# Gated delta-rule linear attention with a 32-expert routed feed-forward layer

A Trainium2 kernel in raw Bass, and a series of changes to it. Each change is traced through the code, then its result is given.

The kernel gives each engine its own instruction stream and orders the streams by hand with semaphores. A setup loop over `B` = 8 batches normalises `x` and computes router logits. After it, `steps` walks `SEQS` = 64 head-and-batch sequences as a two-stage pipeline in which the front half of sequence `nf` runs beside the chunk recurrence of `nk` = `nf - 1`. Buffers such as `KQ`, `MQ`, `VS` and `SG` exist twice and alternate by parity, while the eight PSUM banks are shared, so `hold` waits keep writers and readers of a tile, and any two engines on one bank, apart. A last phase runs 32 experts with double-buffered views of `XT`, then adds, gates and stores the result. `stand` only raises a `passed` counter after a wait.

## The inputs

The reference program's inputs, by name, type and shape:

~~~text
L0_attn_x: float32 [8, 512, 256]
L0_attn_Wq: float32 [1024, 256]
L0_attn_Wk: float32 [1024, 256]
L0_attn_Wv: float32 [1024, 256]
L0_attn_wq_conv: float32 [1024, 1, 4]
L0_attn_wk_conv: float32 [1024, 1, 4]
L0_attn_wv_conv: float32 [1024, 1, 4]
L0_attn_Wfa: float32 [128, 256]
L0_attn_Wfb: float32 [1024, 128]
L0_attn_Wb: float32 [8, 256]
L0_attn_Wga: float32 [128, 256]
L0_attn_Wgb: float32 [1024, 128]
L0_attn_A_log: float32 [8]
L0_attn_dt_bias: float32 [8, 128]
L0_attn_o_norm_w: float32 [128]
L0_attn_Wo: float32 [256, 1024]
L0_ffn_w_router: float32 [256, 32]
L0_ffn_w_gate: float32 [32, 256, 256]
L0_ffn_w_up: float32 [32, 256, 256]
L0_ffn_w_down: float32 [32, 256, 256]
~~~

## The kernel

This version passes the check below. Parts that the changes do not touch are left out, as marked.

~~~python
import concourse.bass as bass
from concourse import mybir
from contextlib import ExitStack
F32 = mybir.dt.float32
I32 = mybir.dt.int32
U32 = mybir.dt.uint32
ALU = mybir.AluOpType
ACT = mybir.ActivationFunctionType
AX = mybir.AxisListType
B, T, HID = 8, 512, 256
H, D, TAPS = 8, 128, 4
E, F = 32, 256
TOK = B * T
P = 128
KH = HID // P
NC = T // P
NT = TOK // P
SEQS = B * H
CAP = -(-TOK * 5 // (4 * E))
SLOTS = E * CAP
CAPB = CAP - P
HALF = P // 2
Q = 32
NB = P // Q
EPS_QK, EPS_NORM, EPS_LN = 1e-6, 1e-5, 1e-5
Q_EPS = EPS_NORM * float(D) ** 2
W_Q, W_K, W_V, W_F, W_G = 0, KH * D, 2 * KH * D, 3 * KH * D, 3 * KH * D + D
W_CONV = W_G + D
W_DT = W_CONV + 3 * TAPS
W_A = W_DT + 1
W_COLS = W_A + 1
O_COLS = HID + 1
C_ID = 0
C_TRI = C_ID + P
C_ONE = C_TRI + P
C_ID32 = C_ONE + P
C_BLK = C_ID32 + Q
C_LOW = C_BLK + P
C_REV = C_LOW + 5 * Q
C_TOK = C_REV + E
C_COLS = C_TOK + NT
M_DIAG = 0
M_LEV = P
M_COLS = M_LEV + 5 * HALF
# ... lines 45 to 68 left out
class Signal:
    def __init__(self, ctx, nc, name, per):
        self.sem = ctx.enter_context(nc.semaphore(name))
        self.per = per
    def at(self, n, k):
        return n * self.per + k
def stand(eng, passed):
    eng.sem_inc(passed, 1)
def hold(eng, signal, n, k):
    value = signal.at(n, k)
    if isinstance(value, int) and value <= 0:
        return
    eng.wait_ge(signal.sem, value)
def build(nc, x, wpack, wopack, wsmall, wgate, wup, wdown, cst, msk, out, slots, ys):
    ctx = ExitStack()
    with ctx:
        def sb(name, shape, dt=F32):
            return ctx.enter_context(nc.sbuf_tensor(name, shape, dt))
        def bank(name):
            return ctx.enter_context(nc.psum_tensor(name, [P, 512], F32))
        def sig(name, per=1):
            return Signal(ctx, nc, name, per)
        C = sb("C", [P, C_COLS])
        M = sb("M", [P, M_COLS], I32)
        XN = sb("XN", [P, NT, HID])
        XT = sb("XT", [P, KH, TOK])
        ACC = sb("ACC", [P, NT, HID])
        FG = sb("FG", [P, 2, TOK])
        FA, GA = FG[:, 0, :], FG[:, 1, :]
        BETA = sb("BETA", [P, H, NT])
        ident = C[:, C_ID:C_ID + P]
        W = sb("W", [P, W_COLS])
        WO = sb("WO", [P, O_COLS])
        WOS = sb("WOS", [P, HID])
        NEGA = sb("NEGA", [P, 1])
        EXA = sb("EXA", [P, 1])
        Y = sb("Y", [P, 3, T])
        RAW = sb("RAW", [P, 2, T])
        SQ = Y[:, 0:2, :]
        GABS = sb("GABS", [P, T])
        GREL = sb("GREL", [P, T])
        GU = sb("GU", [P, T])
        GL = sb("GL", [P, T])
        DEC = GL
        TOT = GABS
        VR = GU
        KQ = [sb(f"KQ{p}", [P, 2, T]) for p in range(2)]
        MQ = [sb(f"MQ{p}", [P, NC, 2, P]) for p in range(2)]
        K5 = [sb(f"K5{p}", [P, NC, P]) for p in range(2)]
        K6 = [sb(f"K6{p}", [HALF, NC, HALF]) for p in range(2)]
        VS = [sb(f"VS{p}", [P, NC, P]) for p in range(2)]
        KST = [sb(f"KST{p}", [P, NC, P]) for p in range(2)]
        SG = [sb(f"SG{p}", [P, T]) for p in range(2)]
        AT = [sb(f"AT{p}", [P, NC]) for p in range(2)]
        ZK = [sb(f"ZK{p}", [P, 2 * NC]) for p in range(2)]
        CV = [sb(f"CV{p}", [P, NC]) for p in range(2)]
        RC = sb("RC", [P, NC])
        RI = sb("RI", [P, NC])
        EXPO = sb("EXPO", [P, 2 * NC])
        BI = sb("BI", [P, NC, Q])
        BT = sb("BT", [P, NC, Q])
        UU = sb("UU", [P, NC, Q])
# ... lines 131 to 133 left out
        PI = sb("PI", [P, NC, P])
        ST = [sb(f"ST{p}", [P, P]) for p in range(2)]
        RV = sb("RV", [P, P])
        DL = sb("DL", [P, P])
        OSQ = sb("OSQ", [P, P])
        GT = sb("GT", [P, P])
        FY = sb("FY", [P, NC])
        FR = sb("FR", [P, NC])
        WS = sb("WS", [P, KH, 2 * P + E + H])
        XS = KQ[0][:, :, :].rearrange("p a (b d) -> p (a b) d", d=HID)
        XC = KQ[1][:, :, :].rearrange("p a (b d) -> p (a b) d", d=HID)
        BST = sb("BST", [P, NC, 6])
        MV = sb("MV", [P, NC, 2])
        VE = sb("VE", [P, NC])
        RS = sb("RS", [P, NC])
        RL = VR[0:E + H, :]
        LG = RAW[:, :, :].rearrange("p a (b e) -> p (a b) e", e=E)
        R1 = KQ[0][:, :, :].rearrange("p a (b e) -> p (a b) e", e=E)
        R2 = Y[:, 0:2, :].rearrange("p a (b e) -> p (a b) e", e=E)
        ROW = sb("ROW", [P, 10, NT])
        SCI = sb("SCI", [P, NT], U32)
        GAI = sb("GAI", [P, NT], U32)
        PJ = [bank("PJ0"), bank("PJ1")]
        PL = [bank("PL0"), bank("PL1")]
        PR, PO, PV, PM = bank("PR"), bank("PO"), bank("PV"), bank("PM")
# ... lines 159 to 213 left out
        def head(n):
            return n // B if isinstance(n, int) else n >> 3
        def batch(n):
            return n % B if isinstance(n, int) else n & (B - 1)
        def steps(eng, step):
            step(0, 0, None, 1)
            step(1, 1, 0, 0)
            with eng.Fori(1, SEQS // 2) as i:
                n = 2 * i
                step(n, 0, n - 1, 1)
                step(n + 1, 1, n, 0)
            step(None, 0, SEQS - 1, 1)
        def halves(t, l, side):
            s = 1 << l
            if len(t.shape) == 3:
                return t.rearrange("p a (b u s) -> p a b u s", u=2, s=s)[:, :, :, side, :]
            return t.rearrange("p (b u s) -> p b u s", u=2, s=s)[:, :, side, :]
# ... lines 231 to 235 left out
        def totals(l, p):
            if l == 0:
                return DEC[:, :]
            if l == 7:
                return AT[p][:, :]
            return TOT[:, tot_at[l]:tot_at[l] + (T >> l)]
        xt_flat = XT[:, :, :].rearrange("p a t -> p (a t)")
        EW = [xt_flat[:, p * 1536:(p + 1) * 1536].rearrange("p (w k f) -> p w k f", w=3, k=KH) for p in range(2)]
        EX = [xt_flat[:, 3072 + p * 512:3072 + (p + 1) * 512].rearrange("p (a d) -> p a d", a=2) for p in range(2)]
        EXT = [xt_flat[:, 4096 + p * 320:4096 + p * 320 + KH * CAP].rearrange("p (k c) -> p k c", k=KH) for p in range(2)]
        EH = [xt_flat[:, 4736 + p * 320:4736 + p * 320 + KH * CAP].rearrange("p (k c) -> p k c", k=KH) for p in range(2)]
        ES = [xt_flat[:, 5376 + p * 320:5376 + p * 320 + KH * CAP].rearrange("p (k c) -> p k c", k=KH) for p in range(2)]
        EY = [xt_flat[:, 6016 + p * 512:6016 + (p + 1) * 512].rearrange("p (a d) -> p a d", a=2) for p in range(2)]
        YG = FG[:, :, :].rearrange("p a (t d) -> p (a t) d", d=HID)
        FX = [RAW, KQ[0]]
        FX = [t[:, :, :].rearrange("p a (b d) -> p (a b) d", d=HID) for t in FX]
        FO = [t[:, 0:2, :].rearrange("p a (b d) -> p (a b) d", d=HID) for t in (KQ[1], Y)]
        def build_experts_sp(sp):
            sp.wait_ge(proj.sem, proj.at(SEQS, 0))
            sp.wait_ge(s_sc.sem, 16 * NT)
            def load(i, p, first):
                e = 2 * i + p
                if not first:
                    sp.wait_ge(e_ym.sem, e_ym.at(e, 0) - 2)
                    stand(sp, passed["sp"])
                for m, w in enumerate((wgate, wup, wdown)):
                    sp.dma_start(EW[p][:, m, :, :], w[bass.ds(e, 1)].rearrange("a (k q) f -> q (a k) f", q=P)
                                 ).then_inc(e_w[p].sem, 16)
                if not first:
                    sp.wait_ge(e_tr.sem, e_tr.at(e, 0) - 1)
                    stand(sp, passed["sp"])
                sp.dma_start(EX[p][:, 0, :], slots[bass.ds(e * CAP, P), :]).then_inc(e_x[p].sem, 16)
                sp.dma_start(EX[p][0:CAPB, 1, :], slots[bass.ds(e * CAP + P, CAPB), :]).then_inc(e_x[p].sem, 16)
            load(0, 0, True)
            load(0, 1, True)
            with sp.Fori(1, E // 2) as i:
                load(i, 0, False)
                load(i, 1, False)
            xv = x.rearrange("(t p) d -> p t d", p=P)
            def final(i, p, first):
                b = 2 * i + p
                if not first:
                    sp.wait_ge(f_v.sem, f_v.at(b, 0) - 2)
                    stand(sp, passed["sp"])
                sp.dma_start(FX[p], xv[:, bass.ds(b * NC, NC), :]).then_inc(f_x[p].sem, 16)
            sp.wait_ge(acc.sem, acc.at(SEQS, 0))
            final(0, 0, True)
            final(0, 1, True)
            with sp.Fori(1, B // 2) as i:
                final(i, 0, False)
                final(i, 1, False)
        @block.sync
        def _(sp):
            sp.dma_start(C[:, :], cst).then_inc(s_cst.sem, 16)
            sp.dma_start(M[:, :], msk).then_inc(s_cst.sem, 16)
            sp.dma_start(WS[:, :, :], wsmall).then_inc(s_ws.sem, 16)
            sp.dma_start(W[:, :], wpack[0]).then_inc(w_ready.sem, 16)
            sp.dma_start(WO[:, :], wopack[0]).then_inc(wo_ready.sem, 16)
            xv = x.rearrange("(t p) d -> p t d", p=P)
            with sp.Fori(0, B) as b:
                sp.wait_ge(s_xc.sem, b * NC)
                stand(sp, passed["sp"])
                sp.dma_start(XS[:, :, :], xv[:, bass.ds(b * NC, NC), :]).then_inc(s_x.sem, 16)
            sp.wait_ge(s_zero.sem, 1)
            n0 = NT * P
            sp.dma_start(slots[0:n0, :].rearrange("(t p) d -> p t d", p=P), ACC[:, :, :]).then_inc(s_zd.sem, 16)
            sp.dma_start(slots[n0:SLOTS, :].rearrange("(t p) d -> p t d", p=P),
                         ACC[:, 0:(SLOTS - n0) // P, :]).then_inc(s_zd.sem, 16)
            with sp.Fori(1, H) as h:
                sp.wait_ge(proj.sem, proj.at(h * B, 0))
                stand(sp, passed["sp"])
                sp.wait_ge(conv.sem, conv.at(h * B, 0))
                stand(sp, passed["sp"])
                sp.wait_ge(dec.sem, dec.at(h * B, 0))
                stand(sp, passed["sp"])
                sp.dma_start(W[:, :], wpack[bass.ds(h, 1)].rearrange("a p w -> p (a w)")).then_inc(w_ready.sem, 16)
                sp.wait_ge(wos.sem, wos.at(h * B, 0))
                stand(sp, passed["sp"])
                sp.dma_start(WO[:, :], wopack[bass.ds(h, 1)].rearrange("a p w -> p (a w)")).then_inc(wo_ready.sem, 16)
            build_experts_sp(sp)
        @block.tensor
        def _(pe):
# ... lines 318 to 320 left out
            with pe.Fori(0, B) as b:
# ... lines 322 to 337 left out
                    last = mm(PL[1][:, :], WS[:, k, P:2 * P], rhs[k], start=k == 0, stop=k == KH - 1)
                last.then_inc(s_ga.sem, 1)
                pe.wait_ge(s_rls.sem, b)
                stand(pe, passed["pe"])
                for k in range(KH):
                    last = mm(PR[0:E + H, :], WS[:, k, 2 * P:2 * P + E + H], rhs[k], start=k == 0, stop=k == KH - 1)
                last.then_inc(s_rl.sem, 1)
                pe.wait_ge(s_rls.sem, b + 1)
                pe.wait_ge(s_lg.sem, b)
                pe.wait_ge(s_bt.sem, b)
                stand(pe, passed["pe"])
                for c in range(NC):
                    last = nc.tensor.transpose(PO[:, c * (E + H):(c + 1) * (E + H)], RL[:, c * P:(c + 1) * P],
                                               ident[0:E + H, 0:E + H])
                last.then_inc(s_rlt.sem, 1)
            pe.wait_ge(s_oh.sem, 1)
            oh = R2[:, :, :].rearrange("p t e -> p (t e)")
# ... lines 355 to 361 left out
            def step(nf, pf, nk, pk):
# ... lines 363 to 386 left out
                def inverse_v(l):
                    hold(pe, bnew, nk, l + 1)
                    if l == 0:
                        hold(pe, mask, nk, 6)
                    for c in range(NC):
                        last = mm(PV[:, c * Q:(c + 1) * Q], MQ[pk][:, c, 0, :], BI[:, c, :], start=True, stop=True)
                    last.then_inc(vmm.sem, 1)
                def inverse_w(l):
                    hold(pe, umask, nk, l + 1)
                    hold(pe, pexp, nk, l + 1)
                    for c in range(NC):
                        last = mm(PV[:, P + c * Q:P + (c + 1) * Q], PI[:, c, :], UU[:, c, :], start=True, stop=True)
                    last.then_inc(wmm.sem, 1)
# ... lines 400 to 406 left out
                if nk is not None:
                    hold(pe, bnew, nk, 6)
                    hold(pe, up5, nk, 4)
                    for c in range(NC):
                        last = mm(PV[:, c * Q:(c + 1) * Q], K5[pk][:, c, :], BI[:, c, :], start=True, stop=True)
                    last.then_inc(vmm.sem, 1)
                if nf is not None:
# ... lines 414 to 416 left out
                    for a in range(2):
                        for c in range(NC):
                            last = mm(PO[:, 136 + a * NC + c:137 + a * NC + c], SQ[:, a, c * P:(c + 1) * P],
                                      C[:, C_ONE:C_ONE + 1], start=True, stop=True)
                    last.then_inc(ssum.sem, 1)
                if nk is not None:
                    hold(pe, u5e, nk, 2)
                    hold(pe, u5c, nk, 1)
                    hold(pe, pexp, nk, 6)
                    hold(pe, btr, nk, 5)
                    for c in range(NC):
                        mm(PV[:, P + c * Q:P + (c + 1) * Q], U5[:, c, :], BT[:, c, :], start=True, stop=True)
                    for c in range(NC):
                        last = mm(PV[:, 2 * P + c * Q:2 * P + (c + 1) * Q], PI[:, c, :], UU[:, c, :], start=True, stop=True)
                    last.then_inc(wmm.sem, 1)
                if nf is not None:
# ... lines 433 to 437 left out
                if nk is not None:
                    hold(pe, b64, nk, 3)
                    hold(pe, up6, nk, 2)
                    hold(pe, p5, nk, 2)
                    stand(pe, passed["pe"])
                    for c in range(NC):
                        last = mm(PV[HALF:P, c * HALF:(c + 1) * HALF], K6[pk][:, c, :], B64[:, c, :], start=True, stop=True)
                    last.then_inc(vmm.sem, 1)
                    hold(pe, u6, nk, 1)
                    stand(pe, passed["pe"])
                    for c in range(NC):
                        last = mm(PV[0:HALF, 256 + c * HALF:256 + (c + 1) * HALF], U6[HALF:P, c, :],
                                  PI[HALF:P, c, HALF:P], start=True, stop=True)
                    last.then_inc(wmm.sem, 1)
                def diagonal():
                    hold(pe, silu, nf, 1)
                    hold(pe, up5, nf, 0)
                    for c in range(NC):
                        last = mm(PL[1][:, c * P:(c + 1) * P], RAW[:, 0, c * P:(c + 1) * P],
                                  RAW[:, 1, c * P:(c + 1) * P], start=True, stop=True)
                    last.then_inc(lev.sem, 1)
                def level(l):
                    hold(pe, kq, nf, l + 1)
                    if l >= 1:
                        hold(pe, ks, nf, l)
                    if l == 0:
                        hold(pe, up6, nf, 0)
                    else:
                        hold(pe, mask, nf, l)
                    for c in range(NC):
                        last = mm(PL[l % 2][:, c * P:(c + 1) * P], RAW[:, 0, c * P:(c + 1) * P],
                                  halves(KQ[pf][:, :, c * P:(c + 1) * P], l, 1), start=True, stop=True)
                    last.then_inc(lev.sem, 1)
                def carry_in(c):
                    hold(pe, st, nk, c)
                    mm(PR[:, 0:P], KQ[pk][:, 0, c * P:(c + 1) * P], ST[c % 2][:, :], start=True, stop=True
                       ).then_inc(r1.sem, 1)
                def delta(c):
                    if c == 0:
                        hold(pe, p6, nk, 1)
                        hold(pe, vsc, nk, NC)
                        rhs = VS[pk][:, 0, :]
                    else:
                        hold(pe, rv, nk, c)
                        rhs = RV[:, :]
                    mm(PR[:, P:2 * P], PI[:, c, :], rhs, start=True, stop=True).then_inc(dmm.sem, 1)
                def state_out(c):
                    hold(pe, dl, nk, c + 1)
                    if c == 0:
                        hold(pe, kst, nk, 1)
                    if c < NC - 1:
                        mm(PR[:, 2 * P:3 * P], KST[pk][:, c, :], DL[:, :], start=True, stop=True).then_inc(smm.sem, 1)
                    hold(pe, osq, nk, c)
                    hold(pe, gt, nk, c)
                    if c > 0:
                        mm(PV[:, 0:P], ST[c % 2][:, :], KQ[pk][:, 1, c * P:(c + 1) * P], start=True, stop=False)
                    mm(PV[:, 0:P], DL[:, :], MQ[pk][:, c, 1, :], start=c == 0, stop=True).then_inc(omm.sem, 1)
                def project_out(c):
                    hold(pe, osq, nk, c + 1)
                    hold(pe, acc, nk, c)
                    mm(PO[:, 128 + c:129 + c], OSQ[:, :], C[:, C_ONE:C_ONE + 1], start=True, stop=True).then_inc(oss.sem, 1)
                    hold(pe, gt, nk, c + 1)
                    hold(pe, wos, nk, 1)
                    mm(PO[:, 256:512], GT[:, :], WOS[:, :], start=True, stop=True).then_inc(outm.sem, 1)
                f, k = nf is not None, nk is not None
                if f: diagonal()
# ... lines 504 to 525 left out
            steps(pe, step)
            def expert(i, p, first):
                e = 2 * i + p
                pe.wait_ge(e_x[p].sem, e_x[p].at(i, 32))
                if not first:
                    pe.wait_ge(e_xt.sem, e_xt.at(e, 0))
                for k in range(KH):
                    nc.tensor.transpose(PM[:, k * CAP:k * CAP + P], EX[p][:, 0, k * P:(k + 1) * P], ident)
                    last = nc.tensor.transpose(PM[:, k * CAP + P:(k + 1) * CAP], EX[p][0:CAPB, 1, k * P:(k + 1) * P],
                                               ident[0:CAPB, 0:CAPB])
                last.then_inc(e_tr.sem, 1)
                pe.wait_ge(e_xt.sem, e_xt.at(e, 1))
                pe.wait_ge(e_w[p].sem, e_w[p].at(i, 48))
                if not first:
                    pe.wait_ge(e_h.sem, e_h.at(e, 0))
                for w in range(2):
                    for fh in range(KH):
                        for k in range(KH):
                            last = mm(PJ[w][:, fh * CAP:(fh + 1) * CAP], EW[p][:, w, k, fh * P:(fh + 1) * P],
                                      EXT[p][:, k, :], start=k == 0, stop=k == KH - 1)
                    last.then_inc(e_gu.sem, 1)
                pe.wait_ge(e_h.sem, e_h.at(e, 1))
                if not first:
                    pe.wait_ge(e_y.sem, e_y.at(e, 0))
                for a, (lo, hi) in enumerate(((0, P), (P, CAP))):
                    for fh in range(KH):
                        last = mm(PL[a][0:hi - lo, 0:HID], EH[p][:, fh, lo:hi], EW[p][:, 2, fh, :],
                                  start=fh == 0, stop=fh == KH - 1)
                    last.then_inc(e_ym.sem, 1)
            expert(0, 0, True)
            expert(0, 1, False)
            with pe.Fori(1, E // 2) as i:
                expert(i, 0, False)
                expert(i, 1, False)
        @block.scalar
        def _(act):
            A = nc.scalar.activation
            with act.Fori(0, B) as b:
# ... lines 564 to 570 left out
                A(RL[:, :], PR[0:E + H, :], ACT.Copy).then_inc(s_rls.sem, 1)
                act.wait_ge(s_rlt.sem, b + 1)
                A(BETA[:, :, bass.ds(b * NC, NC)],
                  PO[:, 0:NC * (E + H)].rearrange("p (c e) -> p e c", c=NC)[:, E:E + H, :],
                  ACT.Tanh, scale=0.5).then_inc(s_bt.sem, 1)
            act.wait_ge(s_ex.sem, 1)
            A(LG[:, :, :], LG[:, :, :], ACT.Exp).then_inc(s_exd.sem, 1)
            def step(nf, pf, nk, pk):
                if nf is not None:
# ... lines 580 to 611 left out
                    hold(act, ssum, nf, 0)
                    A(SQ[:, :, :], RAW[:, :, :], ACT.Square).then_inc(sq.sem, 1)
                    hold(act, proj, nf, 5)
                    hold(act, gt, nf, -NC)
                    A(SG[pf][:, :], PJ[0][:, :], ACT.Tanh, scale=0.5).then_inc(gate.sem, 1)
                if nk is not None:
                    hold(act, vmm, nk, 6)
                    hold(act, u5c, nk, 1)
                    for g in range(2):
                        lo = g * HALF
                        A(U5[lo + Q:lo + 2 * Q, :, lo:lo + Q],
                          PV[lo + Q:lo + 2 * Q, 0:P].rearrange("p (c q) -> p c q", c=NC), ACT.Copy).then_inc(u5e.sem, 1)
                    hold(act, wmm, nk, 6)
                    hold(act, b64, nk, 3)
                    hold(act, pexp, nk, 6)
                    for g in range(2):
                        lo = g * HALF
                        A(PI[lo:lo + Q, :, lo + Q:lo + 2 * Q],
                          PV[lo:lo + Q, P:2 * P].rearrange("p (c q) -> p c q", c=NC), ACT.Copy, scale=-1.0
                          ).then_inc(p5.sem, 1)
                if nf is not None:
                    hold(act, vtr, nf, 1)
                    hold(act, rinv, nf, 1)
                    hold(act, dmm, nf, -NC)
                    for c in range(NC):
                        A(VS[pf][:, c, :], PM[:, c * P:(c + 1) * P], ACT.Copy, scale=RI[:, c:c + 1]).then_inc(vsc.sem, 1)
                if nk is not None:
                    hold(act, wmm, nk, 7)
                    A(PI[0:HALF, :, HALF:P], PV[0:HALF, 256:512].rearrange("p (c q) -> p c q", c=NC), ACT.Copy,
                      scale=-1.0).then_inc(p6.sem, 1)
                    for c in range(NC):
                        hold(act, dmm, nk, c + 1)
                        hold(act, omm, nk, c)
                        A(DL[:, :], PR[:, P:2 * P], ACT.Copy).then_inc(dl.sem, 1)
                        hold(act, omm, nk, c + 1)
                        hold(act, oss, nk, c)
                        A(OSQ[:, :], PV[:, 0:P], ACT.Square).then_inc(osq.sem, 1)
                if nf is not None:
                    hold(act, lev, nf, 7)
                    hold(act, mask, nf, 6)
                    for g in range(2):
                        lo = g * HALF
                        src = PL[1][lo:lo + Q, :].rearrange("p (c k i) -> p c k i", c=NC, k=2)
# ... lines 655 to 664 left out
                    A(KST[pf][:, :, :].rearrange("p c d -> p (c d)"), PM[:, :], ACT.Copy).then_inc(kst.sem, 1)
            act.wait_ge(s_zero.sem, 1)
            steps(act, step)
            def expert(i, p, first):
                e = 2 * i + p
                act.wait_ge(e_gu.sem, e_gu.at(e, 1))
                if not first:
                    act.wait_ge(e_h.sem, e_h.at(e, 0))
                A(ES[p][:, :, :].rearrange("p k c -> p (k c)"), PJ[0][:, 0:KH * CAP], ACT.Silu).then_inc(e_s.sem, 1)
                if not first:
                    act.wait_ge(e_yo[p].sem, e_yo[p].at(i, 0))
                for a, rows in enumerate((P, CAPB)):
                    act.wait_ge(e_ym.sem, e_ym.at(e, a + 1))
                    A(EY[p][0:rows, a, :], PL[a][0:rows, 0:HID], ACT.Copy).then_inc(e_y.sem, 1)
                act.wait_ge(e_y.sem, e_y.at(e, 2))
                act.dma_start(ys[bass.ds(e * CAP, P), :], EY[p][:, 0, :]).then_inc(e_yo[p].sem, 16)
                act.dma_start(ys[bass.ds(e * CAP + P, CAPB), :], EY[p][0:CAPB, 1, :]).then_inc(e_yo[p].sem, 16)
            expert(0, 0, True)
            expert(0, 1, True)
            with act.Fori(1, E // 2) as i:
                expert(i, 0, False)
                expert(i, 1, False)
            ov = out.rearrange("(t p) d -> p t d", p=P)
            def final(i, p, first):
                b = 2 * i + p
                act.wait_ge(f_p.sem, f_p.at(b, 1))
                if not first:
                    act.wait_ge(f_o[p].sem, f_o[p].at(i, 0))
                A(FO[p], XN[:, bass.ds(b * NC, NC), :], ACT.Silu).then_inc(f_s.sem, 1)
                act.wait_ge(f_v.sem, f_v.at(b, 2))
                act.dma_start(ov[:, bass.ds(b * NC, NC), :], FO[p]).then_inc(f_o[p].sem, 16)
            final(0, 0, True)
            final(0, 1, True)
            with act.Fori(1, B // 2) as i:
                final(i, 0, False)
                final(i, 1, False)
            for p in range(2):
                act.wait_ge(f_o[p].sem, f_o[p].at(B // 2, 0))
        @block.vector
        def _(dve):
            V = nc.vector
            V.memset(ACC[:, :, :], 0.0)
            for t in (MQ[0], MQ[1], K5[0], K5[1], U5):
                V.memset(t[:], 0.0)
# ... lines 709 to 712 left out
            with dve.Fori(0, B) as b:
                dve.wait_ge(s_x.sem, (b + 1) * 16)
                for c in range(NC):
                    V.bn_stats(BST[:, c, :], XS[:, c, :]).then_inc(s_stats.sem, 1)
                for c in range(NC):
                    dve.wait_ge(s_stats.sem, b * NC + c + 1)
                    stand(dve, passed["dve"])
                    V.bn_aggr(MV[:, c, :], BST[:, c, :]).then_inc(s_aggr.sem, 1)
                dve.wait_ge(s_aggr.sem, (b + 1) * NC)
                V.tensor_scalar(VE[:, :], MV[:, :, 1], EPS_LN, None, ALU.add).then_inc(s_var.sem, 1)
# ... lines 723 to 729 left out
                V.tensor_copy(XT[:, 0, bass.ds(b * T, T)], PJ[0][:, :]).then_inc(s_xt0.sem, 1)
                dve.wait_ge(s_ga.sem, b + 1)
                V.tensor_copy(GA[:, bass.ds(b * T, T)], PL[1][:, :]).then_inc(s_gar.sem, 1)
                dve.wait_ge(s_bt.sem, b + 1)
                V.tensor_copy(LG[:, bass.ds(b * NC, NC), :],
                              PO[:, 0:NC * (E + H)].rearrange("p (c e) -> p c e", c=NC)[:, :, 0:E]).then_inc(s_lg.sem, 1)
            rt = [0]
            def link(i):
                rt[0] += 1
                i.then_inc(s_rt.sem, 1)
                dve.wait_ge(s_rt.sem, rt[0])
            dve.wait_ge(s_bt.sem, B)
            V.tensor_scalar(BETA[:, :, :], BETA[:, :, :], 0.5, 0.5, ALU.mult, ALU.add).then_inc(s_beta.sem, 1)
            dve.wait_ge(s_lg.sem, B)
            mx, km, gt_, se, pos, ok, slot, scat, gath, tmp = (ROW[:, i, :] for i in range(10))
            def over_e(row):
                return row.unsqueeze(2).broadcast_to([P, NT, E])
# ... lines 747 to 778 left out
            def step(nf, pf, nk, pk):
                f, k = nf is not None, nk is not None
                def convolve(j):
                    src = PJ[(j + 1) % 2]
                    hold(dve, tap, nf, j + 1)
                    for i, lag in enumerate((1, 2, 3)):
                        if i:
                            hold(dve, conv, nf, 3 * j + i)
                        w = W_CONV + j * TAPS + TAPS - 1 - lag
                        V.scalar_tensor_tensor(Y[:, j, lag:T], src[:, 0:T - lag], W[:, w:w + 1], Y[:, j, lag:T],
                                               ALU.mult, ALU.add).then_inc(conv.sem, 1)
                def inverse_u(l):
                    hold(dve, vmm, nk, l + 1)
                    low = C[:, C_LOW + l * Q:C_LOW + (l + 1) * Q].unsqueeze(1).broadcast_to([P, NC, Q])
                    V.tensor_tensor(UU[:, :, :], PV[:, 0:P].rearrange("p (c q) -> p c q", c=NC), low, ALU.mult
                                    ).then_inc(umask.sem, 1)
                def inverse_b(l):
                    hold(dve, wmm, nk, l + 1)
                    V.tensor_tensor(BI[:, :, :], BI[:, :, :], PV[:, P:2 * P].rearrange("p (c q) -> p c q", c=NC),
                                    ALU.subtract).then_inc(bnew.sem, 1)
                    hold(dve, bnew, nk, l + 2)
                    hold(dve, pexp, nk, l + 1)
                    V.transpose(BT[:, :, :].rearrange("p c q -> p (c q)"), BI[:, :, :].rearrange("p c q -> p (c q)")
                                ).then_inc(btr.sem, 1)
# ... lines 803 to 818 left out
                if k:
                    hold(dve, vmm, nk, 6)
                    V.tensor_copy(UU[:, :, :], PV[:, 0:P].rearrange("p (c q) -> p c q", c=NC)).then_inc(u5c.sem, 1)
                    hold(dve, bnew, nk, 6)
                    for g in range(2):
                        V.tensor_copy(B64[g * Q:(g + 1) * Q, :, g * Q:(g + 1) * Q], BI[g * Q:(g + 1) * Q, :, :]
                                      ).then_inc(b64.sem, 1)
                if f:
                    hold(dve, ssum, nf, 1)
                    z = ZK[pf]
                    V.tensor_scalar(z[:, :], PO[:, 136:136 + 2 * NC], D * EPS_QK, None, ALU.add).then_inc(zk.sem, 1)
                    hold(dve, zk, nf, 1)
                    V.reciprocal(RC[:, :], z[:, 0:NC]).then_inc(zk.sem, 1)
# ... lines 832 to 836 left out
                if k:
                    hold(dve, wmm, nk, 6)
                    V.tensor_scalar(B64[Q:2 * Q, :, 0:Q],
                                    PV[Q:2 * Q, 2 * P:3 * P].rearrange("p (c q) -> p c q", c=NC), -1.0, None,
                                    ALU.mult).then_inc(b64.sem, 1)
                    hold(dve, vmm, nk, 7)
                    V.tensor_copy(U6[HALF:P, :, :], PV[HALF:P, 0:256].rearrange("p (c q) -> p c q", c=NC)
                                  ).then_inc(u6.sem, 1)
                if f:
                    hold(dve, silu, nf, 1)
                    hold(dve, dec, nf, 1)
                    hold(dve, omm, nf, -NC)
                    V.tensor_tensor(KQ[pf][:, :, :], RAW[:, :, :],
                                    DEC[:, :].unsqueeze(1).broadcast_to([P, 2, T]), ALU.mult).then_inc(kq.sem, 1)
                def merge(l):
                    s = 1 << l
                    hold(dve, lev, nf, l + 2)
                    if l:
                        hold(dve, tot, nf, l)
                        hold(dve, kq, nf, l + 1)
                    nb = T // (2 * s)
                    left = totals(l, pf).rearrange("p (b u) -> p b u", u=2)[:, :, 0]
                    for a in range(2):
                        right = halves(KQ[pf][:, a, :], l, 1)
                        i = V.tensor_tensor(right, right, left.unsqueeze(2).broadcast_to([P, nb, s]), ALU.mult)
                    i.then_inc(kq.sem, 1)
                def keep(l):
                    hold(dve, lev, nf, l + 2)
                    if l < 0:
                        hold(dve, vmm, nf, -7)
                        stand(dve, passed["dve"])
                        V.copy_predicated(MQ[pf][:, :, 1, :],
                                          M[:, M_DIAG:M_DIAG + P].unsqueeze(1).broadcast_to([P, NC, P]),
                                          PL[1][:, :].rearrange("p (c i) -> p c i", c=NC)).then_inc(mask.sem, 1)
                        return
                    s = 1 << l
                    nb = HALF // s
                    m = M[:, M_LEV + l * HALF:M_LEV + (l + 1) * HALF].rearrange("p (b s) -> p b s", s=s)
                    hold(dve, mask, nf, l + 1)
                    stand(dve, passed["dve"])
                    V.copy_predicated(halves(MQ[pf][:, :, :, :].rearrange("p c k i -> p (c k) i"), l, 1),
                                      m.unsqueeze(1).broadcast_to([P, 2 * NC, nb, s]),
                                      PL[l % 2][:, :].rearrange("p (a b s) -> p a b s", a=2 * NC, s=s)
                                      ).then_inc(mask.sem, 1)
                def next_state(c):
                    hold(dve, smm, nk, c + 1)
                    if c == 0:
                        V.tensor_copy(ST[1][:, :], PR[:, 2 * P:3 * P]).then_inc(st.sem, 1)
                    else:
                        hold(dve, st, nk, c)
                        hold(dve, omm, nk, c)
                        V.scalar_tensor_tensor(ST[(c + 1) % 2][:, :], ST[c % 2][:, :], AT[pk][:, c:c + 1],
                                               PR[:, 2 * P:3 * P], ALU.mult, ALU.add).then_inc(st.sem, 1)
                def right_side(c):
                    hold(dve, r1, nk, c)
                    hold(dve, dmm, nk, c)
                    V.tensor_tensor(RV[:, :], VS[pk][:, c, :], PR[:, 0:P], ALU.subtract).then_inc(rv.sem, 1)
                def gated(c):
                    hold(dve, omm, nk, c + 1)
                    hold(dve, osq, nk, c + 1)
                    hold(dve, outm, nk, c)
                    V.scalar_tensor_tensor(GT[:, :], SG[pk][:, c * P:(c + 1) * P], 1.0, PV[:, 0:P], ALU.add, ALU.mult
                                           ).then_inc(gt.sem, 1)
                def out_square(c):
                    hold(dve, outm, nk, c + 1)
                    V.tensor_scalar(FY[:, c:c + 1], PO[:, 128 + c:129 + c], ZK[pk][:, NC + c:NC + c + 1], 1.0 / D,
                                    ALU.add, ALU.mult).then_inc(fy.sem, 1)
                def accumulate(c):
                    hold(dve, outm, nk, c + 1)
                    hold(dve, fr, nk, c + 1)
                    dst = ACC[:, bass.ds(batch(nk) * NC + c, 1), :].rearrange("p a d -> p (a d)")
                    V.scalar_tensor_tensor(dst, PO[:, 256:512], FR[:, c:c + 1], dst, ALU.mult, ALU.add
                                           ).then_inc(acc.sem, 1)
                if f: merge(0); keep(-1); keep(0)
# ... lines 911 to 926 left out
                    out_square(3)
                    accumulate(3)
            steps(dve, step)
            def expert(i, p, first):
                e = 2 * i + p
                dve.wait_ge(e_tr.sem, e_tr.at(e, 1))
                if not first:
                    dve.wait_ge(e_gu.sem, e_gu.at(e, 0) - 2)
                V.tensor_copy(EXT[p][:, :, :].rearrange("p k c -> p (k c)"), PM[:, 0:KH * CAP]).then_inc(e_xt.sem, 1)
                dve.wait_ge(e_gu.sem, e_gu.at(e, 2))
                dve.wait_ge(e_s.sem, e_s.at(e, 1))
                if not first:
                    dve.wait_ge(e_ym.sem, e_ym.at(e, 0) - 2)
                V.tensor_tensor(EH[p][:, :, :].rearrange("p k c -> p (k c)"),
                                ES[p][:, :, :].rearrange("p k c -> p (k c)"), PJ[1][:, 0:KH * CAP], ALU.mult
                                ).then_inc(e_h.sem, 1)
            expert(0, 0, True)
            expert(0, 1, True)
            with dve.Fori(1, E // 2) as i:
                expert(i, 0, False)
                expert(i, 1, False)
            dve.wait_ge(f_g.sem, 16 * NT)
            def add_experts(b):
                y, xn = YG[:, bass.ds(b * NC, NC), :], XN[:, bass.ds(b * NC, NC), :]
                w = gt_[:, bass.ds(b * NC, NC)].unsqueeze(2).broadcast_to([P, NC, HID])
                V.tensor_tensor(y, y, w, ALU.mult).then_inc(f_y.sem, 1)
                dve.wait_ge(f_y.sem, b + 1)
                V.tensor_tensor(xn, xn, y, ALU.add).then_inc(f_p.sem, 1)
            with dve.Fori(0, B) as b:
                add_experts(b)
            def last(i, p):
                b = 2 * i + p
                dve.wait_ge(f_s.sem, f_s.at(b, 1))
                V.tensor_tensor(FO[p], FO[p], ACC[:, bass.ds(b * NC, NC), :], ALU.mult).then_inc(f_v.sem, 1)
                dve.wait_ge(f_x[p].sem, f_x[p].at(i, 16))
                dve.wait_ge(f_v.sem, f_v.at(b, 1))
                V.tensor_tensor(FO[p], FO[p], FX[p], ALU.add).then_inc(f_v.sem, 1)
# ... lines 964 to 967 left out
        def _(pool):
            G = nc.gpsimd
# ... lines 970 to 980 left out
            def step(nf, pf, nk, pk):
                f, k = nf is not None, nk is not None
                def spread(l):
                    hold(pool, btr, nk, l + 1)
                    hold(pool, wmm, nk, l + 1)
                    G.tensor_tensor(PI[:, :, :].rearrange("p c (n q) -> p c n q", n=NB),
                                    BT[:, :, :].unsqueeze(2).broadcast_to([P, NC, NB, Q]),
                                    C[:, C_BLK:C_BLK + P].rearrange("p (n q) -> p n q", n=NB).unsqueeze(1
                                    ).broadcast_to([P, NC, NB, Q]), ALU.mult).then_inc(pexp.sem, 1)
                if k:
                    hold(pool, zk, nk, 4)
                    hold(pool, dmm, nk, 0)
                    G.tensor_tensor(PI[:, :, :], ident.unsqueeze(1).broadcast_to([P, NC, P]),
                                    CV[pk][:, :].unsqueeze(2).broadcast_to([P, NC, P]), ALU.mult).then_inc(pexp.sem, 1)
                    spread(0)
                if f:
                    hold(pool, gu, nf, 1)
                    stand(pool, passed["pool"])
                    G.tensor_scalar(GABS[:, :], GU[:, :], 1.0, -1.0, ALU.add, ALU.add).then_inc(gp.sem, 1)
                    hold(pool, gl, nf, 1)
                    G.tensor_tensor(GREL[:, :], GREL[:, :], GL[:, :], ALU.add).then_inc(gp.sem, 1)
# ... lines 1002 to 1032 left out
                def out_norm(c):
                    hold(pool, fy, nk, c + 1)
                    hold(pool, acc, nk, c - NC)
                    G.tensor_tensor(FR[:, c:c + 1], FY[:, c:c + 1], EXPO[:, NC:NC + 1], ALU.pow).then_inc(fr.sem, 1)
# ... lines 1037 to 1048 left out
def kernel(L0_attn_x, L0_attn_Wq, L0_attn_Wk, L0_attn_Wv, L0_attn_wq_conv, L0_attn_wk_conv, L0_attn_wv_conv,
# ... lines 1050 to 1054 left out
    def a(v):
        return np.ascontiguousarray(np.asarray(v))
    def by_head(w):
        return a(w).reshape(H, D, KH, P).transpose(0, 3, 2, 1).reshape(H, P, KH * D)
# ... lines 1059 to 1083 left out
    aps = [nc.dram_tensor(n, v.shape, mybir.dt.from_np(v.dtype), kind="ExternalInput").ap() for n, v in arrays.items()]
    out = nc.dram_tensor("out_dram", (TOK, HID), F32, kind="ExternalOutput").ap()
    slots = nc.dram_tensor("slots_dram", (SLOTS + TOK, HID), F32, kind="Internal").ap()
    ys = nc.dram_tensor("expert_out_dram", (SLOTS, HID), F32, kind="Internal").ap()
# ... lines 1088 to 1091 left out
~~~

## The check

Each version is built for the chip and then run in the instruction-level simulator with its race detector on. The run must end, and the outputs must be finite and agree with the reference within bounds. A version can fail by a data race (a PSUM bank conflict among them), a semaphore race, a deadlock, NaN or inf, wrong values, a read of memory that it has not written, or a refusal by the build. The simulator fills memory that was never written with NaN and refuses most reads of bytes that still belong to an earlier tile.

## Change 1, to the kernel above

~~~diff
--- before.py
+++ after.py
@@ -616,13 +616,11 @@
                     A(SG[pf][:, :], PJ[0][:, :], ACT.Tanh, scale=0.5).then_inc(gate.sem, 1)
                 if nk is not None:
                     hold(act, vmm, nk, 6)
-                    hold(act, u5c, nk, 1)
                     for g in range(2):
                         lo = g * HALF
                         A(U5[lo + Q:lo + 2 * Q, :, lo:lo + Q],
                           PV[lo + Q:lo + 2 * Q, 0:P].rearrange("p (c q) -> p c q", c=NC), ACT.Copy).then_inc(u5e.sem, 1)
                     hold(act, wmm, nk, 6)
-                    hold(act, b64, nk, 3)
                     hold(act, pexp, nk, 6)
                     for g in range(2):
                         lo = g * HALF
@@ -632,7 +630,7 @@
                 if nf is not None:
                     hold(act, vtr, nf, 1)
                     hold(act, rinv, nf, 1)
-                    hold(act, dmm, nf, -NC)
+                    hold(act, dmm, nf, -2 * NC)
                     for c in range(NC):
                         A(VS[pf][:, c, :], PM[:, c * P:(c + 1) * P], ACT.Copy, scale=RI[:, c:c + 1]).then_inc(vsc.sem, 1)
                 if nk is not None:
@@ -645,10 +643,9 @@
                         A(DL[:, :], PR[:, P:2 * P], ACT.Copy).then_inc(dl.sem, 1)
                         hold(act, omm, nk, c + 1)
                         hold(act, oss, nk, c)
-                        A(OSQ[:, :], PV[:, 0:P], ACT.Square).then_inc(osq.sem, 1)
+                        A(OSQ[:, :], PO[:, 0:P], ACT.Square).then_inc(osq.sem, 1)
                 if nf is not None:
                     hold(act, lev, nf, 7)
-                    hold(act, mask, nf, 6)
                     for g in range(2):
                         lo = g * HALF
                         src = PL[1][lo:lo + Q, :].rearrange("p (c k i) -> p c k i", c=NC, k=2)
~~~

On the scalar engine, the change drops the `u5c`, `b64` and `mask` holds, moves the `dmm` hold before the `VS[pf]` writes to `-2 * NC`, and makes the `OSQ` square read `PO[:, 0:P]`. Two things are to be checked: whether scalar reads of `PV` and vector accesses to it stay ordered as needed, and whether `PO[:, 0:P]` holds the output chunk that `omm` announces.

Behind `hold(act, vmm, nk, 6)` the scalar engine reads `PV` on partitions 32–63 and 96–127. Behind `hold(dve, vmm, nk, 6)` the vector engine reads all of `PV[:, 0:P]` and raises `u5c`. Without the `u5c` hold, one matmul group releases both onto one bank. `omm` announces `PV[:, 0:P]`, written by `state_out`, so squaring `PO[:, 0:P]` takes columns those matmuls do not write.

Both faults need `nk`, and `step(0, 0, None, 1)` runs first without one. There the lost `mask` hold decides. `hold(act, lev, nf, 7)` is satisfied by `level(5)`, which itself holds `mask` only to 5, the increment of `keep(3)`. `keep(4)` makes the sixth, writing columns such as 48–63 of each `MQ[pf]` part.

The scalar block takes the level-5 product, columns 32–63 and 96–127, from `PL[1]`. Its query part belongs in `MQ[pf]`: `state_out` multiplies by all of `MQ[pk][:, c, 1, :]`, while the five level blocks of `M` end at level 4. That write and the one in `keep(4)` overlap in `MQ[0]`, and no wait orders them.

Verdict: it fails with a data race.

Result: the version failed with a data race.

~~~text
RaceCondition: Single-core race (core 0)
WRITE(MQ0) without proper synchronization with prior op WRITE(MQ0) which is DVE instruction #223, but this WRITE is only synchronized with DVE instructions through #222.
Prior Instruction I-2595 : DVE CopyPredicated out=[dt.float32@MQ0_set+16:[[1024, 128], [32, 32], [1, 16]]] in=[dt.int32@M_set+384:[[448, 128], [0, 8], [1, 64]], dt.float32@PL0_set:[[512, 128], [1, 512]]]  update:S[mask]++1
Current Instruction I-1716 : ACT Activation out=[dt.float32@MQ0_set+160:[[1024, 32], [256, 4], [1, 32]]] in=[dt.float32@PL1_set+64:[[512, 32], [128, 4], [1, 32]], 0, 1, 0] func=ActivationFunctionType.Copy  update:S[up5]++1
~~~

## Change 2, to the kernel above

~~~diff
--- before.py
+++ after.py
@@ -730,7 +730,7 @@
                 V.tensor_copy(XT[:, 0, bass.ds(b * T, T)], PJ[0][:, :]).then_inc(s_xt0.sem, 1)
                 dve.wait_ge(s_ga.sem, b + 1)
                 V.tensor_copy(GA[:, bass.ds(b * T, T)], PL[1][:, :]).then_inc(s_gar.sem, 1)
-                dve.wait_ge(s_bt.sem, b + 1)
+                dve.wait_ge(s_rlt.sem, b + 1)
                 V.tensor_copy(LG[:, bass.ds(b * NC, NC), :],
                               PO[:, 0:NC * (E + H)].rearrange("p (c e) -> p c e", c=NC)[:, :, 0:E]).then_inc(s_lg.sem, 1)
             rt = [0]
@@ -845,7 +845,7 @@
                 if f:
                     hold(dve, silu, nf, 1)
                     hold(dve, dec, nf, 1)
-                    hold(dve, omm, nf, -NC)
+                    hold(dve, omm, nf, -2 * NC)
                     V.tensor_tensor(KQ[pf][:, :, :], RAW[:, :, :],
                                     DEC[:, :].unsqueeze(1).broadcast_to([P, 2, T]), ALU.mult).then_inc(kq.sem, 1)
                 def merge(l):
@@ -864,7 +864,6 @@
                     hold(dve, lev, nf, l + 2)
                     if l < 0:
                         hold(dve, vmm, nf, -7)
-                        stand(dve, passed["dve"])
                         V.copy_predicated(MQ[pf][:, :, 1, :],
                                           M[:, M_DIAG:M_DIAG + P].unsqueeze(1).broadcast_to([P, NC, P]),
                                           PL[1][:, :].rearrange("p (c i) -> p c i", c=NC)).then_inc(mask.sem, 1)
@@ -873,7 +872,6 @@
                     nb = HALF // s
                     m = M[:, M_LEV + l * HALF:M_LEV + (l + 1) * HALF].rearrange("p (b s) -> p b s", s=s)
                     hold(dve, mask, nf, l + 1)
-                    stand(dve, passed["dve"])
                     V.copy_predicated(halves(MQ[pf][:, :, :, :].rearrange("p c k i -> p (c k) i"), l, 1),
                                       m.unsqueeze(1).broadcast_to([P, 2 * NC, nb, s]),
                                       PL[l % 2][:, :].rearrange("p (a b s) -> p a b s", a=2 * NC, s=s)
~~~

On the vector engine, the change makes the `LG` copy wait on `s_rlt` instead of `s_bt`, moves the `omm` hold before the `KQ[pf]` write to `-2 * NC`, and removes two `stand` calls in `keep`. Two things are to be checked: whether the `LG` read of `PO` stays apart from the scalar engine's `BETA` read, and whether every earlier reader of `KQ[pf]` has finished before the write.

In each trip of the batch loop the tensor engine transposes `RL` into `PO[:, 0:160]` and raises `s_rlt` once. The scalar engine waits with `act.wait_ge(s_rlt.sem, b + 1)`, reads `PO` into `BETA` and raises `s_bt`. The vector copy into `LG` now waits for that same `s_rlt` target, so one increment releases both reads, and the scalar read's own `s_bt` no longer stands between them.

`PO` is one bank and both reads span partitions 0–127. The Trainium skill's page on PSUM states that two engines on one bank and quadrant collide, a ScalarE read with a VectorE read included and disjoint columns included, with wrong data returned. The pair is unordered from the trip `b` = 0.

`KQ[pf]` was last used by sequence `nf - 2`. In the preceding step the vector engine's `accumulate(3)` held `outm` to 4 for it; that matmul held `gt` to 4, and `gated(3)` held `omm` to 4. The lower `omm` target therefore exposes no reader. The break is at `PO`.

Verdict: it fails with a data race.

Result: the version failed with a data race.

~~~text
PsumBankConflict: PSUM bank conflict (core 0): DVE READ(PO) and the earlier Activation READ(PO) both use PSUM bank 5, partitions 0-31, and nothing orders them: the earlier instruction is Activation instruction #5 and engine DVE is only synchronized with Activation instructions through #4. Two engines may not access one 2048-byte PSUM bank within the same 32-partition quadrant at the same time, reads included and whether or not their bytes overlap (here partitions 0-127 on Activation and 0-127 on DVE): the bank is one single-ported RAM per partition and the hardware does not arbitrate. On trn2 the NEFF runs to completion and NRT reports TRAINIUM_NC_ERROR_TYPE_PSUM_COLLISION (NRT_EXEC_COMPLETED_WITH_ERR, code 1004), a colliding read can return corrupted data and a colliding Activation or DVE write is mostly dropped; measured for every pairing of a PE write, an Activation read or write and a DVE read or write in one block, clean across quadrants and across banks. Order the two with a semaphore wait, or put them on different banks. (neuron-cc's scheduler fences such pairs, in a pass concourse does not run; Tile serializes the accesses to each PSUM bank.)
[cut]
~~~

## Change 3, to the kernel above

~~~diff
--- before.py
+++ after.py
@@ -257,13 +257,11 @@
                 e = 2 * i + p
                 if not first:
                     sp.wait_ge(e_ym.sem, e_ym.at(e, 0) - 2)
-                    stand(sp, passed["sp"])
                 for m, w in enumerate((wgate, wup, wdown)):
                     sp.dma_start(EW[p][:, m, :, :], w[bass.ds(e, 1)].rearrange("a (k q) f -> q (a k) f", q=P)
                                  ).then_inc(e_w[p].sem, 16)
                 if not first:
                     sp.wait_ge(e_tr.sem, e_tr.at(e, 0) - 1)
-                    stand(sp, passed["sp"])
                 sp.dma_start(EX[p][:, 0, :], slots[bass.ds(e * CAP, P), :]).then_inc(e_x[p].sem, 16)
                 sp.dma_start(EX[p][0:CAPB, 1, :], slots[bass.ds(e * CAP + P, CAPB), :]).then_inc(e_x[p].sem, 16)
             load(0, 0, True)
@@ -272,11 +270,11 @@
                 load(i, 0, False)
                 load(i, 1, False)
             xv = x.rearrange("(t p) d -> p t d", p=P)
+            ov = out.rearrange("(t p) d -> p t d", p=P)
             def final(i, p, first):
                 b = 2 * i + p
                 if not first:
                     sp.wait_ge(f_v.sem, f_v.at(b, 0) - 2)
-                    stand(sp, passed["sp"])
                 sp.dma_start(FX[p], xv[:, bass.ds(b * NC, NC), :]).then_inc(f_x[p].sem, 16)
             sp.wait_ge(acc.sem, acc.at(SEQS, 0))
             final(0, 0, True)
@@ -294,23 +292,19 @@
             xv = x.rearrange("(t p) d -> p t d", p=P)
             with sp.Fori(0, B) as b:
                 sp.wait_ge(s_xc.sem, b * NC)
-                stand(sp, passed["sp"])
                 sp.dma_start(XS[:, :, :], xv[:, bass.ds(b * NC, NC), :]).then_inc(s_x.sem, 16)
             sp.wait_ge(s_zero.sem, 1)
+            zeros = ACC[:, :, :].rearrange("p t d -> p (t d)")
             n0 = NT * P
             sp.dma_start(slots[0:n0, :].rearrange("(t p) d -> p t d", p=P), ACC[:, :, :]).then_inc(s_zd.sem, 16)
             sp.dma_start(slots[n0:SLOTS, :].rearrange("(t p) d -> p t d", p=P),
                          ACC[:, 0:(SLOTS - n0) // P, :]).then_inc(s_zd.sem, 16)
             with sp.Fori(1, H) as h:
                 sp.wait_ge(proj.sem, proj.at(h * B, 0))
-                stand(sp, passed["sp"])
                 sp.wait_ge(conv.sem, conv.at(h * B, 0))
-                stand(sp, passed["sp"])
                 sp.wait_ge(dec.sem, dec.at(h * B, 0))
-                stand(sp, passed["sp"])
                 sp.dma_start(W[:, :], wpack[bass.ds(h, 1)].rearrange("a p w -> p (a w)")).then_inc(w_ready.sem, 16)
                 sp.wait_ge(wos.sem, wos.at(h * B, 0))
-                stand(sp, passed["sp"])
                 sp.dma_start(WO[:, :], wopack[bass.ds(h, 1)].rearrange("a p w -> p (a w)")).then_inc(wo_ready.sem, 16)
             build_experts_sp(sp)
         @block.tensor
@@ -338,14 +332,12 @@
                     last = mm(PL[1][:, :], WS[:, k, P:2 * P], rhs[k], start=k == 0, stop=k == KH - 1)
                 last.then_inc(s_ga.sem, 1)
                 pe.wait_ge(s_rls.sem, b)
-                stand(pe, passed["pe"])
                 for k in range(KH):
                     last = mm(PR[0:E + H, :], WS[:, k, 2 * P:2 * P + E + H], rhs[k], start=k == 0, stop=k == KH - 1)
                 last.then_inc(s_rl.sem, 1)
                 pe.wait_ge(s_rls.sem, b + 1)
                 pe.wait_ge(s_lg.sem, b)
                 pe.wait_ge(s_bt.sem, b)
-                stand(pe, passed["pe"])
                 for c in range(NC):
                     last = nc.tensor.transpose(PO[:, c * (E + H):(c + 1) * (E + H)], RL[:, c * P:(c + 1) * P],
                                                ident[0:E + H, 0:E + H])
@@ -439,12 +431,10 @@
                     hold(pe, b64, nk, 3)
                     hold(pe, up6, nk, 2)
                     hold(pe, p5, nk, 2)
-                    stand(pe, passed["pe"])
                     for c in range(NC):
                         last = mm(PV[HALF:P, c * HALF:(c + 1) * HALF], K6[pk][:, c, :], B64[:, c, :], start=True, stop=True)
                     last.then_inc(vmm.sem, 1)
                     hold(pe, u6, nk, 1)
-                    stand(pe, passed["pe"])
                     for c in range(NC):
                         last = mm(PV[0:HALF, 256 + c * HALF:256 + (c + 1) * HALF], U6[HALF:P, c, :],
                                   PI[HALF:P, c, HALF:P], start=True, stop=True)
@@ -716,7 +706,6 @@
                     V.bn_stats(BST[:, c, :], XS[:, c, :]).then_inc(s_stats.sem, 1)
                 for c in range(NC):
                     dve.wait_ge(s_stats.sem, b * NC + c + 1)
-                    stand(dve, passed["dve"])
                     V.bn_aggr(MV[:, c, :], BST[:, c, :]).then_inc(s_aggr.sem, 1)
                 dve.wait_ge(s_aggr.sem, (b + 1) * NC)
                 V.tensor_scalar(VE[:, :], MV[:, :, 1], EPS_LN, None, ALU.add).then_inc(s_var.sem, 1)
@@ -864,7 +853,6 @@
                     hold(dve, lev, nf, l + 2)
                     if l < 0:
                         hold(dve, vmm, nf, -7)
-                        stand(dve, passed["dve"])
                         V.copy_predicated(MQ[pf][:, :, 1, :],
                                           M[:, M_DIAG:M_DIAG + P].unsqueeze(1).broadcast_to([P, NC, P]),
                                           PL[1][:, :].rearrange("p (c i) -> p c i", c=NC)).then_inc(mask.sem, 1)
@@ -873,7 +861,6 @@
                     nb = HALF // s
                     m = M[:, M_LEV + l * HALF:M_LEV + (l + 1) * HALF].rearrange("p (b s) -> p b s", s=s)
                     hold(dve, mask, nf, l + 1)
-                    stand(dve, passed["dve"])
                     V.copy_predicated(halves(MQ[pf][:, :, :, :].rearrange("p c k i -> p (c k) i"), l, 1),
                                       m.unsqueeze(1).broadcast_to([P, 2 * NC, nb, s]),
                                       PL[l % 2][:, :].rearrange("p (a b s) -> p a b s", a=2 * NC, s=s)
@@ -995,7 +982,6 @@
                     spread(0)
                 if f:
                     hold(pool, gu, nf, 1)
-                    stand(pool, passed["pool"])
                     G.tensor_scalar(GABS[:, :], GU[:, :], 1.0, -1.0, ALU.add, ALU.add).then_inc(gp.sem, 1)
                     hold(pool, gl, nf, 1)
                     G.tensor_tensor(GREL[:, :], GREL[:, :], GL[:, :], ALU.add).then_inc(gp.sem, 1)
~~~

The change removes the `stand` calls that follow waits in the shown code of the sync, tensor, vector and pool engines, and adds the names `ov` and `zeros`. Two things are to be checked: whether each wait, including the consecutive ones before the `W` load, still holds back the instruction it guards, and whether no wait depends on the increments of the `passed` semaphores.

Before the `W` load the sync stream carries `sp.wait_ge` on `proj`, `conv` and `dec`, each at its own `at(h * B, 0)`, and then `sp.dma_start(W[:, :], ...)`. A `stand` is only `eng.sem_inc(passed, 1)`. Without it the stream is three waits and the transfer, and counts that only rise keep an earlier wait true while a later one blocks. The Trainium skill's DMA page places semaphore waits on the issuing sequencer, before dispatch, so the load starts after all three targets.

The other guards keep their values too: `s_rls`, `s_lg` and `s_bt` before the transposes into `PO`, `b64`, `up6` and `p5` before the `K6` matmuls, `s_stats` before `bn_aggr`, `gu` before the `GABS` write.

`hold` waits on `signal.sem` of a `Signal`, while `stand` is handed a semaphore directly. The guarding counts come from data instructions: `bn_stats` raises `s_stats`, and two copies plus one `tensor_scalar` bring `b64` to 3. Dropping `passed` increments changes none of them. `ov` and `zeros` are views; the transfers to `slots` still name `ACC`.

Verdict: it passes the check.

Result: the version passed the check.

## Change 4, on top of change 3

~~~diff
--- before.py
+++ after.py
@@ -543,10 +543,10 @@
                                   start=fh == 0, stop=fh == KH - 1)
                     last.then_inc(e_ym.sem, 1)
             expert(0, 0, True)
-            expert(0, 1, False)
+            expert(1, 1, False)
             with pe.Fori(1, E // 2) as i:
-                expert(i, 0, False)
-                expert(i, 1, False)
+                expert(2 * i, 0, False)
+                expert(2 * i + 1, 1, False)
         @block.scalar
         def _(act):
             A = nc.scalar.activation
@@ -655,8 +655,7 @@
                     A(KST[pf][:, :, :].rearrange("p c d -> p (c d)"), PM[:, :], ACT.Copy).then_inc(kst.sem, 1)
             act.wait_ge(s_zero.sem, 1)
             steps(act, step)
-            def expert(i, p, first):
-                e = 2 * i + p
+            def expert(e, p, first):
                 act.wait_ge(e_gu.sem, e_gu.at(e, 1))
                 if not first:
                     act.wait_ge(e_h.sem, e_h.at(e, 0))
~~~

The change passes `2 * i` and `2 * i + 1` (`1` in the second opening call) to the tensor engine's `expert`, and makes the scalar engine's `expert` take `e` directly. Two things are to be checked: whether the tensor engine's `expert` derives the intended `e` from its new arguments, and whether the scalar engine's calls pass the expert number that its semaphore targets and `ys` offsets need.

The tensor engine's `expert` still opens with `e = 2 * i + p`. `expert(1, 1, False)` gives `e` = 3, and the loop gives `4 * i` and `4 * i + 3`. The second call waits for `e_x[1].at(1, 32)`, the second load into `EX[1]`. The sync engine issues that in `load(1, 1)` only after `e_ym` reaches 2·3 − 2 = 4, and the tensor engine has raised 2. Each waits for the other.

The scalar calls remain `expert(0, 0, True)` and `expert(0, 1, True)`, so the first argument is now `e` = 0 in both. In the second, `e_gu` at 1 and `e_ym` at 1 and 2 are met by expert 0. Its copies into `EY[1]`, a view of `XT`, take `e_y` from 2 to 4, yet `act.wait_ge(e_y.sem, e_y.at(e, 2))` asks for 2, which the first call already supplied.

The store to `ys` then reads `EY[1]` without waiting for the copies that fill it. Queue order does not help: the sequencer waits for dispatch, not completion. This needs only expert 0's matmuls, so it comes before the stall.

Verdict: it fails with a data race.

Result: the version failed with a data race.

~~~text
RaceCondition: Single-core race (core 0)
READ(XT) without proper synchronization with prior op WRITE(XT) which is Activation instruction #2416, but this READ is only synchronized with Activation instructions through #2412. The current op is SDMA packets on HWDGE queue of Activation (qActDynamicHW) engines 0,1,2,3,4,5,6,7,8,9,10,11,12,13,14,15 (#2 on engine 0).
Prior Instruction I-2193 : ACT Activation wait:S[e_ym]>=1 out=[dt.float32@XT_set+6528:[[8192, 128], [1, 256]]] in=[dt.float32@PL0_set:[[512, 128], [1, 256]], 0, 1, 0] func=ActivationFunctionType.Copy  update:S[e_y]++1
[cut]
~~~
